# Startup reordering of the K/V phase (VectorE and TensorE) and a reshaped kernel tail with a deferred final projection

A Trainium2 kernel in raw Bass for eight cores, reviewed for correctness before it was run.

## The reference

~~~python
import numpy as np
import jax
import jax.numpy as jnp
def _softmax(x, axis=-1):
    return jax.nn.softmax(x, axis=axis)
def _gelu(x):
    return jax.nn.gelu(x, approximate=True)
def _silu(x):
    return jax.nn.silu(x)
def _sigmoid(x):
    return jax.nn.sigmoid(x)
def _layernorm(x, axis=-1, eps=1e-5):
    m = jnp.mean(x, axis=axis, keepdims=True)
    v = jnp.var(x, axis=axis, keepdims=True)
    return (x - m) / jnp.sqrt(v + eps)
def _scatter_add(tgt, idx, src, axis=0):
    return tgt.at[idx].add(src)
def _segment_sum(src, seg, n):
    return jax.ops.segment_sum(src, seg, n)
kernel_name = 'mk_seq_preln_d1_jaxref_1024_80472a'
def setup_inputs(seed: int = 0):
    np.random.seed(seed)
    _w = jnp.asarray
    def _L0_attn_setup():
        import jax, jax.numpy as jnp
        import numpy as np
        B, S, D, H, DH, FF = (4, 4096, 1024, 16, 64, 4096)
        EPS = 1e-06
        def _layer_norm(x, g, b):
            m = jnp.mean(x, axis=-1, keepdims=True)
            v = jnp.mean(jnp.square(x - m), axis=-1, keepdims=True)
            return (x - m) * jax.lax.rsqrt(v + 1e-05) * g + b
        key = jax.random.key(seed)
        ks = jax.random.split(key, 8)
        s = 0.02
        return {'src': jax.random.normal(ks[0], (B, S, D), dtype=jnp.float32), 'Wq': jax.random.normal(ks[1], (D, H * DH), dtype=jnp.float32) * s, 'bq': jnp.zeros((H * DH,), jnp.float32), 'Wk': jax.random.normal(ks[2], (D, H * DH), dtype=jnp.float32) * s, 'bk': jnp.zeros((H * DH,), jnp.float32), 'Wv': jax.random.normal(ks[3], (D, H * DH), dtype=jnp.float32) * s, 'bv': jnp.zeros((H * DH,), jnp.float32), 'Wo': jax.random.normal(ks[4], (H * DH, D), dtype=jnp.float32) * s, 'bo': jnp.zeros((D,), jnp.float32), 'W1': jax.random.normal(ks[5], (D, FF), dtype=jnp.float32) * s, 'b1': jnp.zeros((FF,), jnp.float32), 'W2': jax.random.normal(ks[6], (FF, D), dtype=jnp.float32) * s, 'b2': jnp.zeros((D,), jnp.float32), 'g1': jnp.ones((D,), jnp.float32), 'be1': jnp.zeros((D,), jnp.float32), 'g2': jnp.ones((D,), jnp.float32), 'be2': jnp.zeros((D,), jnp.float32)}
    _L0_attn_in = _L0_attn_setup()
    def _L0_ffn_setup():
        import jax, jax.numpy as jnp
        import numpy as np
        R = 64
        key = jax.random.key(seed)
        k1, k2, k3 = jax.random.split(key, 3)
        B, S, D_IN, D_OUT = (8, 4096, 1024, 1024)
        x = jax.random.normal(k1, (B, S, D_IN), dtype=jnp.float32)
        weight = jax.random.normal(k2, (D_OUT, D_IN), dtype=jnp.float32) * (1.0 / np.sqrt(D_IN))
        disha = jax.random.normal(k3, (R, D_OUT), dtype=jnp.float32) * 0.01
        return {'x': x, 'weight': weight, 'disha': disha}
    _L0_ffn_in = _L0_ffn_setup()
    _d = {
        "L0_attn_src": _L0_attn_in["src"],
        "L0_attn_Wq": _L0_attn_in["Wq"],
        "L0_attn_bq": _L0_attn_in["bq"],
        "L0_attn_Wk": _L0_attn_in["Wk"],
        "L0_attn_bk": _L0_attn_in["bk"],
        "L0_attn_Wv": _L0_attn_in["Wv"],
        "L0_attn_bv": _L0_attn_in["bv"],
        "L0_attn_Wo": _L0_attn_in["Wo"],
        "L0_attn_bo": _L0_attn_in["bo"],
        "L0_attn_W1": _L0_attn_in["W1"],
        "L0_attn_b1": _L0_attn_in["b1"],
        "L0_attn_W2": _L0_attn_in["W2"],
        "L0_attn_b2": _L0_attn_in["b2"],
        "L0_attn_g1": _L0_attn_in["g1"],
        "L0_attn_be1": _L0_attn_in["be1"],
        "L0_attn_g2": _L0_attn_in["g2"],
        "L0_attn_be2": _L0_attn_in["be2"],
        "L0_ffn_weight": _L0_ffn_in["weight"],
        "L0_ffn_disha": _L0_ffn_in["disha"],
    }
    _x0 = _d["L0_attn_src"]
    _d["L0_attn_src"] = jax.random.normal(jax.random.fold_in(jax.random.key(seed), 1), (8, 4096, 1024), dtype=_x0.dtype)
    del _x0
    return _d
def reference(L0_attn_src, L0_attn_Wq, L0_attn_bq, L0_attn_Wk, L0_attn_bk, L0_attn_Wv, L0_attn_bv, L0_attn_Wo, L0_attn_bo, L0_attn_W1, L0_attn_b1, L0_attn_W2, L0_attn_b2, L0_attn_g1, L0_attn_be1, L0_attn_g2, L0_attn_be2, L0_ffn_weight, L0_ffn_disha):
    def _L0_attn_ref(src, Wq, bq, Wk, bk, Wv, bv, Wo, bo, W1, b1, W2, b2, g1, be1, g2, be2):
        import jax, jax.numpy as jnp
        import numpy as np
        B, S, D, H, DH, FF = (4, 4096, 1024, 16, 64, 4096)
        EPS = 1e-06
        def _layer_norm(x, g, b):
            m = jnp.mean(x, axis=-1, keepdims=True)
            v = jnp.mean(jnp.square(x - m), axis=-1, keepdims=True)
            return (x - m) * jax.lax.rsqrt(v + 1e-05) * g + b
        b, s = (src.shape[0], src.shape[1])
        q = (src @ Wq + bq).reshape(b, s, H, DH)
        k = (src @ Wk + bk).reshape(b, s, H, DH)
        v = (src @ Wv + bv).reshape(b, s, H, DH)
        Q = jax.nn.elu(q) + 1.0
        K = jax.nn.elu(k) + 1.0
        KV = jnp.einsum('bshd,bshm->bhdm', K, v)
        Z = 1.0 / (jnp.einsum('bshd,bhd->bsh', Q, K.sum(axis=1)) + EPS)
        o = jnp.einsum('bshd,bhdm,bsh->bshm', Q, KV, Z).reshape(b, s, H * DH)
        attn_out = o @ Wo + bo
        x = _layer_norm(src + attn_out, g1, be1)
        y = jax.nn.gelu(x @ W1 + b1, approximate=False) @ W2 + b2
        return _layer_norm(x + y, g2, be2)
    def _L0_ffn_ref(x, weight, disha):
        import jax, jax.numpy as jnp
        import numpy as np
        R = 64
        result = jnp.einsum('bsd,od->bso', x, weight)
        r = disha.shape[0]
        pooled = x.reshape(*x.shape[:-1], x.shape[-1] // r, r).sum(axis=-2)
        return result + pooled @ disha
    x = L0_attn_src
    x = x + _L0_attn_ref(_layernorm(x, axis=-1), L0_attn_Wq, L0_attn_bq, L0_attn_Wk, L0_attn_bk, L0_attn_Wv, L0_attn_bv, L0_attn_Wo, L0_attn_bo, L0_attn_W1, L0_attn_b1, L0_attn_W2, L0_attn_b2, L0_attn_g1, L0_attn_be1, L0_attn_g2, L0_attn_be2)
    x = x + _L0_ffn_ref(_layernorm(x, axis=-1), L0_ffn_weight, L0_ffn_disha)
    return x
~~~

## The kernel before

This version passed the check below.

Parts that the change does not touch are left out, as marked.

~~~python
import contextlib
import numpy as np
import ml_dtypes
import concourse.bass as bass
import concourse.mybir as mybir
from concourse.bass_utils import run_bass_kernel_spmd
F32 = mybir.dt.float32
BF16 = mybir.dt.bfloat16
U8 = mybir.dt.uint8
AF = mybir.ActivationFunctionType
ALU = mybir.AluOpType
S, D, P, T, H, DH, FF = 4096, 1024, 128, 32, 16, 64, 4096
NCH = D // P
NFCH = FF // P
NSUP = T // 2
NG = T // 4
HALF = 512
EPS_LN = 1e-5
EPS_Z = 1e-6
BF = np.dtype(ml_dtypes.bfloat16)
def build_nc():
    nc = bass.Bass("TRN2", target_bir_lowering=False, dynamic_dma_scratch_size=2048)
    x_d = nc.dram_tensor("x", [S, D], F32, kind="ExternalInput").ap()
    wq_d = nc.dram_tensor("Wq", [D, D], F32, kind="ExternalInput").ap()
    wk_d = nc.dram_tensor("Wk", [D, D], F32, kind="ExternalInput").ap()
    wv_d = nc.dram_tensor("Wv", [D, D], F32, kind="ExternalInput").ap()
    wo_d = nc.dram_tensor("Wo", [D, D], F32, kind="ExternalInput").ap()
    w1_d = nc.dram_tensor("W1", [D, FF], F32, kind="ExternalInput").ap()
    w2_d = nc.dram_tensor("W2", [FF, D], F32, kind="ExternalInput").ap()
    wf_d = nc.dram_tensor("WfT", [D, D], F32, kind="ExternalInput").ap()
    dsh_d = nc.dram_tensor("disha2", [P, D], F32, kind="ExternalInput").ap()
    bqc_d = nc.dram_tensor("bqc", [P, NCH], F32, kind="ExternalInput").ap()
    bvc_d = nc.dram_tensor("bvc", [P, NCH], F32, kind="ExternalInput").ap()
    b1_d = nc.dram_tensor("b1c", [P, NFCH], F32, kind="ExternalInput").ap()
    bkb_d = nc.dram_tensor("bkr", [P, D], F32, kind="ExternalInput").ap()
    bob_d = nc.dram_tensor("bor", [P, D], F32, kind="ExternalInput").ap()
    b2b_d = nc.dram_tensor("b2r", [P, D], F32, kind="ExternalInput").ap()
    g1_d = nc.dram_tensor("g1r", [P, D], F32, kind="ExternalInput").ap()
    be1_d = nc.dram_tensor("be1r", [P, D], F32, kind="ExternalInput").ap()
    g2_d = nc.dram_tensor("g2r", [P, D], F32, kind="ExternalInput").ap()
    be2_d = nc.dram_tensor("be2r", [P, D], F32, kind="ExternalInput").ap()
    idb_d = nc.dram_tensor("identb", [P, P], BF16, kind="ExternalInput").ap()
    one_d = nc.dram_tensor("onesb", [P, P], BF16, kind="ExternalInput").ap()
    out_d = nc.dram_tensor("out", [S, D], F32, kind="ExternalOutput").ap()
    qt_d = nc.dram_tensor("qt_s", [NSUP, P, 2, NCH, P], BF16, kind="Internal").ap()
    xb_d = nc.dram_tensor("xb_s", [T, P, D], F32, kind="Internal").ap()
    ARENA = 227072
    es = contextlib.ExitStack()
    with es:
        arena = es.enter_context(nc.sbuf_tensor("arena", [P, ARENA], U8))
# ... lines 51 to 53 left out
        def VB(off, n):
            return av[:, off:off + 2 * n].bitcast(BF16)
        def chunks(v):
            return v.rearrange("p (c s) -> p c s", c=NCH)
        w2_v = [VB(2048 * c, D) for c in range(NFCH)]
        REG = [65536 + 16384 * r for r in range(6)]
# ... lines 60 to 66 left out
        W = 163840
# ... lines 68 to 92 left out
        g2b = VF(W + 36864, D)
        dsh2 = g2b
        x1T = [chunks(VB(W + 45056, NCH * 256)), chunks(VB(W + 40960, NCH * 256))]
        hT = [VB(W + 49152 + 512 * k, 256) for k in range(3)]
        qs = VB(W + 51200, 2 * D).rearrange("p (u c s) -> p u c s", u=2, c=NCH)
        qs1 = VB(W + 20480, 2 * D).rearrange("p (u c s) -> p u c s", u=2, c=NCH)
        nT = chunks(VB(W + 55296, D))
        b2b = VB(W + 32768, D)
        ksb = VB(W + 59392, D).rearrange("p (c s) -> p c s", c=NCH)
        kvz = VB(W + 55296, D)
        hL = [VB(b + 512 * k, 256) for b in (W + 45056, W + 51200, W + 57344) for k in range(8)]
        nbL = [nb, b2b]
        nTL = [nT, chunks(VB(W + 24576, D))]
        o = W + 61440
        identb = VB(o, P)
        onesb = VB(o + 256, P)
        b1c = VF(o + 512, NFCH)
        mrc = VF(o + 640, 2 * T).rearrange("p (k t) -> p k t", k=2)
        m0c, r0c = VF(o + 640, T), VF(o + 768, T)
        nm0c = VF(o + 896, T)
        bqc, bq1c = VF(o + 1024, NCH), VF(o + 1056, NCH)
        bvc, kscol = VF(o + 1088, NCH), VF(o + 1120, NCH)
        bnst = [VF(o + 1152 + 48 * k, 12).rearrange("p (k n) -> p k n", k=2) for k in range(6)]
        mvu = [VF(o + 1440 + 8 * k, 2) for k in range(2)]
        mvt = [VF(o + 1456 + 8 * k, 2) for k in range(2)]
# ... lines 118 to 125 left out
        psY = es.enter_context(nc.psum_tensor("psY", [P, 2048], F32))
        psH = es.enter_context(nc.psum_tensor("psH", [P, 1024], F32))
        psS = es.enter_context(nc.psum_tensor("psS", [P, 1024], F32))
# ... lines 129 to 136 left out
        def sema(name):
            return es.enter_context(nc.semaphore(name))
# ... lines 139 to 174 left out
                                               sema("b_b2"), sema("b_tx"), sema("b_xT"))
        b_den, b_de, b_rc, b_qh = sema("b_den"), sema("b_de"), sema("b_rc"), sema("b_qh")
        b_u, b_bnu, b_mvu, b_ru, b_gu, b_xa = (sema("b_u"), sema("b_bnu"), sema("b_mvu"),
                                               sema("b_ru"), sema("b_gu"), sema("b_xa"))
        b_bnx, b_mvx, b_rx, b_n, b_tn, b_nT, b_wf, b_o = (
            sema("b_bnx"), sema("b_mvx"), sema("b_rx"), sema("b_n"), sema("b_tn"), sema("b_nT"),
            sema("b_wf"), sema("b_o"))
        e_cen, e_tn, e_nT, s_oe = sema("e_cen"), sema("e_tn"), sema("e_nT"), sema("oe_out")
        b_ws, b_et, b_eu, b_ex = sema("b_ws"), sema("b_et"), sema("b_eu"), sema("b_ex")
        def home(j, sub):
            return slot[2 * (j % 3) + sub]
        def side(j):
            return slot[2 * ((j + 2) % 3) + 1]
        def ring(j, k):
            if j == 1:
                return VF(W + (55296, 34816)[k % 2], HALF)
            return slot[2 * (j % 3) + 1][:, HALF * (k % 2):HALF * (k % 2 + 1)]
        def qbuf(j):
            return qs1 if j == 1 else qs
        def k_bank(t):
            return [psK, psV, psH.ap(), psK][t] if t < 4 else psK
        def v_bank(t):
            return [psV, psH.ap(), psK, psV][t] if t < 4 else psV
        QL = NCH * NG - 10
        q_last = [sbank[0], ybank[2], ybank[3]]
# ... lines 200 to 281 left out
        def pool_a(gp):
            def k_sum(t):
# ... lines 284 to 286 left out
                else:
                    gp.wait_ge(a_ks, t)
                    gp.tensor_tensor(kacc[:, :], kacc[:, :], k_buf(t)[:, :],
                                     ALU.add).then_inc(a_ks, 1)
            def w2_load(c):
                gp.dma_start(w2_v[c][:, :], w2_d[c * P:(c + 1) * P, :]).then_inc(s_w2, 16)
            def w_load(t):
                if t == 20:
# ... lines 295 to 308 left out
            for w in range(NCH):
                gp.dma_start(wv_v[:, w, :], wv_d[w * P:(w + 1) * P, :]).then_inc(s_wv[w], 16)
            gp.wait_ge(s_wv[1], 16)
            for w in range(NCH):
# ... lines 313 to 322 left out
        def q_exp(sc, n):
# ... lines 324 to 328 left out
            sc.activation(zq[n % 2][:, :], q_bank(n), AF.Identity,
                          bias=bq1c[:, c:c + 1]).then_inc(a_qe, 1)
        def q_store(eng, g, h):
            eng.wait_ge(a_qt, NCH * g + 4 * (h + 1))
# ... lines 333 to 335 left out
        def act_a(sc):
            def rstd(t):
                sc.wait_ge(a_var, t + 1)
                sc.activation(r0c[:, t:t + 1], r0c[:, t:t + 1], AF.Ln, bias=EPS_LN).then_inc(a_ln, 1)
                sc.wait_ge(a_ln, t + 1)
                sc.activation(r0c[:, t:t + 1], r0c[:, t:t + 1], AF.Exp,
                              scale=-0.5).then_inc(a_rstd, 1)
            def k_exp(t):
                sc.wait_ge(a_z, t + 1)
                if t >= 4:
                    sc.wait_ge(a_kb, t)
                elif t >= 2:
                    sc.wait_ge(a_kb, t - 1)
                sc.activation(e_buf(t)[:, :], z_buf(t)[:, :], AF.Exp, bias=-1.0).then_inc(a_ke, 1)
            def v_out(t):
                sc.wait_ge(a_v, t + 1)
                if t >= 2:
                    sc.wait_ge(a_kv, t - 1)
                sc.activation(vbf[t % 2][:, :], v_bank(t), AF.Copy).then_inc(a_vb, 1)
            def evac(t):
                g, lo = t // 4, (t % 4) * P
                sc.wait_ge(a_tr, t + 1)
                sc.activation(srcT[g % 3][:, :, lo:lo + P], chunks(psT), AF.Copy).then_inc(a_ev, 1)
            sc.dma_start(bkrow, bkb_d[0:1, :]).then_inc(s_bk, 16)
            sc.dma_start(identb[:, :], idb_d).then_inc(s_id, 16)
            sc.dma_start(bqc[:, :], bqc_d).then_inc(s_const, 16)
            sc.wait_ge(a_mem, 3)
            sc.activation(rx[0][:, :], ec[:, :], AF.Exp)
            rstd(0)
            rstd(1)
            evac(0)
            evac(1)
            rstd(2)
            evac(2)
            rstd(3)
            evac(3)
            for t in range(4):
# ... lines 373 to 422 left out
        def dve_a(v):
            def stats(t):
                p = t % 2
                x_done(v, t)
# ... lines 427 to 432 left out
            def norm(t):
# ... lines 434 to 438 left out
                v.tensor_scalar(srcbf[t % 2][:, :], x_buf(t)[:, :], m0c[:, t:t + 1],
                                r0c[:, t:t + 1], ALU.subtract, ALU.mult).then_inc(a_src, 1)
            def x_be2(t):
                if t == 0:
                    v.wait_ge(s_be2, 16)
# ... lines 444 to 447 left out
                v.tensor_tensor(xbst[:, :] if t >= 8 else x_buf(t)[:, :], x_buf(t)[:, :],
                                be2b[:, :], ALU.add).then_inc(a_xb, 1)
            def k_in(t):
                v.wait_ge(a_k, t + 1)
                if t >= 4:
# ... lines 453 to 455 left out
                elif t == 0:
                    v.wait_ge(a_mem, 6)
                v.tensor_tensor(z_buf(t)[:, :], k_bank(t), bk1b[:, :], ALU.add).then_inc(a_z, 1)
            def k_out(t):
                v.wait_ge(a_ke, t + 1)
                k_free(v, t, a_kv)
# ... lines 462 to 464 left out
            v.memset(onerow, 1.0).then_inc(a_one, 1)
            v.memset(ec[:, 0:1], EPS_LN).then_inc(a_mem, 1)
            v.memset(km1[:, 0:1], -1.0).then_inc(a_mem, 1)
            v.memset(kez[:, 0:1], EPS_Z).then_inc(a_mem, 1)
# ... lines 469 to 474 left out
            v.wait_ge(s_const, 16)
            v.tensor_scalar(bk1b[:, :], psH[:, :], 1.0, None, ALU.add).then_inc(a_mem, 1)
            v.tensor_scalar(bq1c[:, :], bqc[:, :], 1.0, None, ALU.add).then_inc(a_mem, 1)
            stats(2)
            norm(2)
            stats(3)
            norm(3)
            k_in(0)
            k_in(1)
            k_out(0)
            k_in(2)
            k_out(1)
            k_in(3)
            stats(4)
            norm(4)
            k_out(2)
            k_out(3)
            stats(5)
            norm(5)
            for t in range(4):
                x_be2(t)
            stats(6)
            norm(6)
            for t in range(4, T):
                if 5 <= t < T - 2:
                    norm(t + 2)
                k_in(t)
                k_out(t)
                for n in q_slots(t)[0]:
                    q_out(v, n)
                if t == T - 2:
                    last_prep(v)
                if t + 3 < T:
                    stats(t + 3)
                if 6 <= t < T - 2:
                    x_be2(t + 2)
                for n in q_slots(t)[1]:
                    q_out(v, n)
                if t in (4, 5):
                    x_be2(2 * t - 4)
                    x_be2(2 * t - 3)
        def q_proj(te, n):
            g, c = n // NCH, n % NCH
            if n in (QL + 1, QL + 2):
                te.wait_ge(a_vb, T)
            elif n >= QL + 3:
                te.wait_ge(a_qe, n - 2)
            elif n >= 2:
                te.wait_ge(a_qe, n - 1)
            elif n == 1:
                te.wait_ge(a_ev, 6)
            for w in range(NCH):
                ii = te.matmul(q_bank(n), wq_v[:, w, c * P:(c + 1) * P], srcT[g % 3][:, w, :],
                               start=(w == 0), stop=(w == NCH - 1))
            ii.then_inc(a_q, 1)
        def kv_sum(te, t):
            te.wait_ge(a_kb, t + 1)
            te.wait_ge(a_vb, t + 1)
            for c in range(NCH):
                ii = te.matmul(psH[:, c * P:(c + 1) * P], vbf[t % 2][:, c * P:(c + 1) * P],
# ... lines 535 to 537 left out
        def pe_a(te):
            def src_tr(t):
# ... lines 540 to 542 left out
                else:
                    te.wait_ge(s_id, 16)
                for c in range(NCH):
                    ii = te.transpose(psT[:, c * P:(c + 1) * P],
                                      srcbf[t % 2][:, c * P:(c + 1) * P], identb[:, :])
                ii.then_inc(a_tr, 1)
            def proj(t, ps, wgt, done):
                lo = (t % 4) * P
                for w in range(NCH):
# ... lines 552 to 597 left out
            te.wait_ge(a_z, 3)
            for w in range(NCH):
                te.wait_ge(s_wv[w], 16)
                part(0, w, v_bank(0), wv_v, a_v)
                part(1, w, v_bank(1), wv_v, a_v)
                if w == 3:
                    te.wait_ge(a_z, 4)
                    for u in range(3):
                        part(2, u, v_bank(2), wv_v, a_v)
                if w >= 3:
                    part(2, w, v_bank(2), wv_v, a_v)
            src_tr(4)
            te.wait_ge(a_vb, 2)
            kv_sum(te, 0)
            proj(3, v_bank(3), wv_v, a_v)
            kv_sum(te, 1)
            src_tr(5)
            te.wait_ge(a_ev, 5)
            te.wait_ge(a_vb, 3)
            proj(4, psK, wk_v, a_k)
            kv_sum(te, 2)
            te.wait_ge(a_vb, 4)
            proj(4, psV, wv_v, a_v)
            kv_sum(te, 3)
            for t in range(5, T):
                if t >= 6:
                    te.wait_ge(s_tr[t % 2], 16 * (t // 2 - 2))
# ... lines 625 to 630 left out
                for n in q_slots(t)[0]:
                    q_proj(te, n)
                te.wait_ge(a_vb, t)
                proj(t, psV, wv_v, a_v)
                for n in q_slots(t)[1]:
# ... lines 636 to 640 left out
        def src_norm(sc, j, sub):
            t = 2 * j + sub
            sc.wait_ge(s_xs[sub], 16 * (j + 1))
            sc.activation(home(j, sub)[:, :], home(j, sub)[:, :], AF.Identity,
                          bias=nm0c[:, t:t + 1], scale=r0c[:, t:t + 1]).then_inc(b_src, 1)
        def bo_add(gp, j, sub):
            gp.wait_ge(b_src, 2 * j + sub + 1)
            gp.tensor_tensor(home(j, sub)[:, :], home(j, sub)[:, :], bob[:, :],
                             ALU.add).then_inc(b_bo, 1)
        def attn(te, j, sub, nh, bank):
            for c in range(NCH):
# ... lines 652 to 655 left out
        def t_add(v, j, sub, nh, bank):
            half = home(j, sub)[:, nh * HALF:(nh + 1) * HALF]
            v.wait_ge(b_at, 4 * j + 2 * sub + nh + 1)
            v.wait_ge(b_bo, 2 * j + sub + 1)
            v.tensor_tensor(half, bank, half, ALU.add).then_inc(b_t, 1)
        def t_stats(v, j, sub):
            n = 2 * j + sub + 1
            v.wait_ge(b_t, 2 * n)
            v.bn_stats(bnst[sub][:, 0, :], home(j, sub)[:, 0:512])
            v.bn_stats(bnst[sub][:, 1, :], home(j, sub)[:, 512:1024]).then_inc(b_bnt, 1)
            v.wait_ge(b_bnt, n)
            v.bn_aggr(mvt[sub][:, :], bnst[sub][:, :, :]).then_inc(b_mvt, 1)
        def t_rstd(gp, j, sub):
            gp.wait_ge(b_mvt, 2 * j + sub + 1)
            gp.tensor_scalar(rt[sub][:, :], mvt[sub][:, 1:2], EPS_LN, None,
                             ALU.add).then_inc(b_et, 1)
            gp.wait_ge(b_et, 2 * j + sub + 1)
            gp.tensor_tensor(rt[sub][:, :], rt[sub][:, :], mhc[:, :], ALU.pow).then_inc(b_rt, 1)
        def x1(v, j, sub):
            n, hm = 2 * j + sub + 1, home(j, sub)
# ... lines 676 to 680 left out
            v.scalar_tensor_tensor(hm[:, :], hm[:, :], rt[sub][:, 0:1], be1b[:, :], ALU.mult,
                                   ALU.add).then_inc(b_x1, 1)
        def x1_cast(sc, j, sub):
            sc.wait_ge(b_x1, 2 * j + sub + 1)
            if j >= 2:
                if sub == 1:
# ... lines 687 to 689 left out
            elif 2 * j + sub >= 1:
                sc.wait_ge(b_tx, 2 * j + sub)
                if j == 1:
                    sc.wait_ge(b_qh, 4)
            sc.activation(nb[:, :], home(j, sub)[:, :], AF.Copy).then_inc(b_x1b, 1)
        def b2_add(gp, j, sub):
            gp.wait_ge(b_x1b, 2 * j + sub + 1)
            gp.wait_ge(b_x1, 2 * j + sub + 1)
            gp.tensor_tensor(home(j, sub)[:, :], home(j, sub)[:, :], b2b[:, :],
                             ALU.add).then_inc(b_b2, 1)
        def x1_turn(sy, j, sub):
            sy.wait_ge(b_x1b, 2 * j + sub + 1)
            sy.wait_ge(b_h, NFCH * (j - 1))
            sy.dma_start_transpose(x1T[j % 2][:, :, sub * P:(sub + 1) * P], nb[:, :]
                                   ).then_inc(s_tx[sub], 16)
        def n_turn(sy, j, sub):
            sy.wait_ge(b_n, 2 * j + sub + 1)
            if 4 * j + 2 * sub > 0:
                sy.wait_ge(b_wf, 4 * j + 2 * sub)
            sy.dma_start_transpose(nT[:, :, :], nb[:, :]).then_inc(s_tn[sub], 16)
        def x1_tr(te, j, sub, bank):
            te.wait_ge(b_x1b, 2 * j + sub + 1)
# ... lines 712 to 730 left out
        def den_out(sc, j, k, bank):
# ... lines 732 to 734 left out
            elif j >= 3:
                sc.wait_ge(s_out[1], 16 * (j - 2))
            sc.activation(ring(j, k), bank, AF.Identity, bias=EPS_Z).then_inc(b_de, 1)
        def q_hat(v, j, k, z, done):
            pair = qbuf(j)[:, :, 2 * k:2 * k + 2, :].rearrange("p u c s -> p c u s")
# ... lines 740 to 749 left out
        def u_add(v, j, k):
            half = home(j, k // 2)[:, (k % 2) * HALF:(k % 2 + 1) * HALF]
            v.wait_ge(b_yd, 4 * j + k + 1)
            v.wait_ge(b_b2, 2 * j + k // 2 + 1)
            v.tensor_tensor(half, ybank[k], half, ALU.add).then_inc(b_u, 1)
        def u_stats(v, j, sub):
            n = 2 * j + sub + 1
            v.wait_ge(b_u, 2 * n)
            v.bn_stats(bnst[2 + sub][:, 0, :], home(j, sub)[:, 0:512])
            v.bn_stats(bnst[2 + sub][:, 1, :], home(j, sub)[:, 512:1024]).then_inc(b_bnu, 1)
            v.wait_ge(b_bnu, n)
            v.bn_aggr(mvu[sub][:, :], bnst[2 + sub][:, :, :]).then_inc(b_mvu, 1)
        def u_rstd(gp, j, sub):
            gp.wait_ge(b_mvu, 2 * j + sub + 1)
            gp.tensor_scalar(ru[sub][:, :], mvu[sub][:, 1:2], EPS_LN, None,
                             ALU.add).then_inc(b_eu, 1)
            gp.wait_ge(b_eu, 2 * j + sub + 1)
            gp.tensor_tensor(ru[sub][:, :], ru[sub][:, :], mhc[:, :], ALU.pow).then_inc(b_ru, 1)
        def u_gain(v, j, sub):
            hm = home(j, sub)
            if j == 0 and sub == 0:
                v.wait_ge(s_g2, 16)
            v.wait_ge(b_mvu, 2 * j + sub + 1)
            v.scalar_tensor_tensor(hm[:, :], hm[:, :], mvu[sub][:, 0:1], g2b[:, :], ALU.subtract,
                                   ALU.mult).then_inc(b_gu, 1)
        def xa(v, j, sub):
            n, hm = 2 * j + sub + 1, home(j, sub)
            v.wait_ge(b_gu, n)
            v.wait_ge(b_ru, n)
            v.wait_ge(s_xb, 16 * n)
            v.scalar_tensor_tensor(hm[:, :], hm[:, :], ru[sub][:, 0:1], side(j)[:, :], ALU.mult,
# ... lines 781 to 820 left out
        M_ACT = [0, 2, 4, 6, 8, 12]
        M_DVE = [j for j in range(2 * NCH) if j not in M_ACT]
# ... lines 823 to 921 left out
        def dve_f(v):
# ... lines 923 to 940 left out
            for r in range(2):
                x, y = r * DH, (r + 1) * DH
                v.wait_ge(f_kv, r + 1)
                v.tensor_tensor(kzp[x:y, :, x:y], kvp[x:y, :, x:y], ztmp[x:y, :, x:y],
                                ALU.add).then_inc(f_kvz, 1)
            v.wait_ge(f_ks, 1)
            v.tensor_copy(kscol[:, :], ps_ks).then_inc(f_kc, 1)
# ... lines 948 to 989 left out
            v.scalar_tensor_tensor(nb[:, :], hm[:, :], rt[1][:, 0:1], be1b[:, :], ALU.mult,
                                   ALU.add).then_inc(b_x1b, 1)
            q_out(v, QL + 7)
            q_out(v, QL + 8)
            v.wait_ge(b_tx, 2)
            v.tensor_copy(x1T[0][:, :, P:2 * P], chunks(hbf)).then_inc(b_xT, 1)
            q_out(v, QL + 9)
            v.scalar_tensor_tensor(hm[:, :], hm[:, :], rt[1][:, 0:1], be1b[:, :], ALU.mult,
                                   ALU.add).then_inc(b_x1, 1)
        def pe_f(te):
            def m_proj(j):
# ... lines 1001 to 1076 left out
        def sync_b(sy, i):
# ... lines 1078 to 1086 left out
            else:
                sy.wait_ge(b_xa, 2 * i - 1)
                xb_in(sy, i - 1, 1)
                n_turn(sy, i - 1, 0)
                if i + 1 < NSUP:
                    sy.wait_ge(b_xa, 2 * i)
                    x_in(sy, i + 1, 1)
                n_turn(sy, i - 1, 1)
                if i + 2 < NSUP:
                    sy.wait_ge(b_at, 4 * (i + 2))
                    q_in(sy, i + 2)
                if i + 1 < NSUP:
                    x1_turn(sy, i + 1, 0)
                o_store(sy, i - 1, 0)
                o_store(sy, i - 1, 1)
                if i + 1 < NSUP:
                    x1_turn(sy, i + 1, 1)
            if i + 2 < NSUP:
                if i >= 1:
                    sy.wait_ge(s_out[0], 16 * i)
                x_in(sy, i + 2, 0)
                sy.wait_ge(b_qh, 4 * (i + 2))
            else:
                sy.wait_ge(s_out[1], 16 * i)
            xb_in(sy, i, 0)
        def pool_b(gp, i):
            def w_sum(h):
                c, lo = h // 2, HALF * (h % 2)
                gp.wait_ge(s_wf[h % 2], 16 * (h // 2 + 1))
                if h == 0:
                    gp.wait_ge(s_dsh, 16)
                gp.tensor_tensor(wf_v[:, c, lo:lo + HALF], zring[h % 2], dsh2[:, lo:lo + HALF],
                                 ALU.add).then_inc(b_ws, 1)
            if i == 0:
                bo_add(gp, 1, 0)
                for h in range(8):
# ... lines 1123 to 1154 left out
        LAST = NSUP - 1
        EARLY = NFCH - len(hL)
# ... lines 1157 to 1161 left out
        def act_b(sc, i):
            pre, post, far = i + 1 < NSUP, i >= 1, i + 2 < NSUP
            for c in range(NFCH):
# ... lines 1165 to 1171 left out
                if n >= 3 and n < NFCH * LAST + EARLY:
                    if c == 2:
                        sc.wait_ge(b_yd, 4 * i)
                    else:
                        sc.wait_ge(b_y, y_done(n - 3))
                sc.activation(h_buf(n)[:, :], hbank[n % 2], AF.Gelu,
                              bias=b1c[:, c:c + 1]).then_inc(b_g, 1)
                if c == 13 and pre and post:
                    src_norm(sc, i + 1, 1)
# ... lines 1181 to 1202 left out
        def dve_b(v, i):
# ... lines 1204 to 1223 left out
            if pre:
                x1(v, i + 1, 0)
            if post:
                xa(v, i - 1, 1)
                n_norm(v, i - 1, 1)
                o_add(v, i - 1, 0, 0, sbank[0])
                o_add(v, i - 1, 0, 1, sbank[1])
            if pre:
                t_add(v, i + 1, 1, 0, sbank[0])
                t_add(v, i + 1, 1, 1, sbank[1])
                t_stats(v, i + 1, 1)
                x1(v, i + 1, 1)
            if post:
                o_add(v, i - 1, 1, 0, sbank[0])
                o_add(v, i - 1, 1, 1, sbank[1])
            if far:
                for k in range(4):
                    q_scale(v, i + 2, k)
        def y_step(te, n):
            i, c = n // NFCH, n % NFCH
            te.wait_ge(b_g, n + 1)
            if n == 0:
                te.wait_ge(s_w2, 16 * (NFCH - 1))
                te.wait_ge(a_qe, NCH * NG)
            if n == NFCH - 1:
                te.wait_ge(s_w2b, 16)
            for k in range(2 if n >= NFCH * LAST + EARLY else 4):
                if c == 0 and i >= 1:
                    te.wait_ge(b_u, 4 * (i - 1) + k + 1)
                ii = te.matmul(ybank[k], h_buf(n)[:, (k // 2) * P:(k // 2 + 1) * P],
                               w2_v[c][:, (k % 2) * HALF:(k % 2 + 1) * HALF], start=(c == 0),
                               stop=(c == NFCH - 1))
                if c == NFCH - 1:
                    ii.then_inc(b_yd, 1)
            if c < NFCH - 1:
                ii.then_inc(b_y, 1)
        def pe_b(te, i):
            pre, post, far = i + 1 < NSUP, i >= 1, i + 2 < NSUP
            for c in range(NFCH):
# ... lines 1263 to 1290 left out
                if c == 12 and post:
                    if pre:
                        te.wait_ge(b_t, 4 * (i + 1) + 1)
                    else:
                        te.wait_ge(b_o, 4 * (i - 2) + 3)
                    if i == 1:
                        te.wait_ge(b_ws, 16)
                    final(te, i - 1, 0, 0, sbank[0])
                if c == 13 and post:
                    if pre:
                        te.wait_ge(b_t, 4 * (i + 1) + 2)
                    else:
                        te.wait_ge(b_o, 4 * (i - 2) + 4)
                    final(te, i - 1, 0, 1, sbank[1])
                if c == (14 if post else 15) and pre:
                    if post:
                        te.wait_ge(b_o, 4 * (i - 1) + 1)
                    else:
                        te.wait_ge(b_t, 4 * (i + 1) + 1)
                    attn(te, i + 1, 1, 0, sbank[0])
                if c == (15 if post else 16) and pre:
                    if post:
                        te.wait_ge(b_o, 4 * (i - 1) + 2)
                    else:
                        te.wait_ge(b_t, 4 * (i + 1) + 2)
                    attn(te, i + 1, 1, 1, sbank[1])
                if c == 16 and post:
                    if pre:
                        te.wait_ge(b_t, 4 * (i + 1) + 3)
                    else:
                        te.wait_ge(b_o, 4 * (i - 1) + 1)
                    final(te, i - 1, 1, 0, sbank[0])
                if c == 17 and post:
                    if pre:
                        te.wait_ge(b_t, 4 * (i + 1) + 4)
                    else:
                        te.wait_ge(b_o, 4 * (i - 1) + 2)
                    final(te, i - 1, 1, 1, sbank[1])
                if c == 19 and not post:
                    te.wait_ge(b_t, 4 * (i + 1) + 3)
                    x1_tr(te, 1, 0, sbf[0])
                if c == (20 if post else 21) and far:
                    te.wait_ge(s_q, 16 * (i + 2))
                    if post:
                        te.wait_ge(b_o, 4 * (i - 1) + 3)
                    else:
                        te.wait_ge(b_xT, 3)
                    den(te, i + 2, 0, sbank[0], b_den)
                if c == (21 if post else 22) and far:
                    if post:
                        te.wait_ge(b_o, 4 * (i - 1) + 4)
                    else:
                        te.wait_ge(b_t, 4 * (i + 1) + 4)
                    den(te, i + 2, 1, sbank[1], b_den)
                if c == 24 and not post:
# ... lines 1346 to 1348 left out
                    te.wait_ge(b_de, 4 * (i + 1) + 1)
                    den(te, i + 2, 2, sbank[0], b_den)
                if c == (25 if post else 26) and far:
                    if post:
                        te.wait_ge(b_de, 4 * (i + 1) + 2)
                    else:
                        te.wait_ge(b_xT, 4)
                    den(te, i + 2, 3, sbank[1], b_den)
        eF = [[psH[:, 0:512], psH[:, 512:1024]], [ybank[0], ybank[1]]]
        def sync_e(sy):
            sy.wait_ge(b_xa, 2 * LAST + 1)
            xb_in(sy, LAST, 1)
            o_store(sy, LAST, 0)
            sy.wait_ge(b_o, 4 * LAST + 3)
            sy.dma_start(out_d[(T - 1) * P:T * P, 0:HALF], home(LAST, 1)[:, 0:HALF]
                         ).then_inc(s_out[1], 16)
            sy.wait_ge(s_out[0], 16 * NSUP)
            sy.wait_ge(s_out[1], 16 * NSUP)
            sy.wait_ge(s_oe, 16)
        def pool_e(gp):
            for sub in range(2):
                u_rstd(gp, LAST, sub)
                x_rstd(gp, LAST, sub)
        def act_e(sc):
            for sub in range(2):
                for nh in range(2):
                    sc.wait_ge(e_tn, 2 * sub + nh + 1)
                    if nh == 0:
                        sc.wait_ge(b_wf, 4 * LAST)
                    sc.activation(nTL[sub][:, 4 * nh:4 * nh + 4, :],
                                  sbf[nh][:, 0:HALF].rearrange("p (c s) -> p c s", c=4),
                                  AF.Copy).then_inc(e_nT, 1)
            sc.wait_ge(b_o, 4 * LAST + 4)
            sc.dma_start(out_d[(T - 1) * P:T * P, HALF:D], home(LAST, 1)[:, HALF:D]
                         ).then_inc(s_oe, 16)
        def dve_e(v):
            def sums(sub):
                n, hm = 2 * LAST + sub + 1, home(LAST, sub)
                for nh in range(2):
                    u_add(v, LAST, 2 * sub + nh)
                    v.wait_ge(b_u, 4 * LAST + 2 * sub + nh + 1)
                    ii = v.bn_stats(bnst[2 + sub][:, nh, :], hm[:, nh * HALF:(nh + 1) * HALF])
                ii.then_inc(b_bnu, 1)
                v.wait_ge(b_bnu, n)
                v.bn_aggr(mvu[sub][:, :], bnst[2 + sub][:, :, :]).then_inc(b_mvu, 1)
            def centre(sub):
                v.wait_ge(b_mvx, 2 * LAST + sub + 1)
                if sub == 0:
                    v.wait_ge(s_tn[1], 16 * LAST)
                for nh in range(2):
                    v.tensor_scalar(nbL[sub][:, nh * HALF:(nh + 1) * HALF],
                                    home(LAST, sub)[:, nh * HALF:(nh + 1) * HALF],
                                    mvx[sub][:, 0:1], None, ALU.subtract).then_inc(e_cen, 1)
            def scaled(sub):
                for nh in range(2):
                    half = home(LAST, sub)[:, nh * HALF:(nh + 1) * HALF]
                    v.wait_ge(b_wf, 4 * LAST + 2 * sub + nh + 1)
                    if nh == 0:
                        v.wait_ge(b_rx, 2 * LAST + sub + 1)
                    v.scalar_tensor_tensor(half, eF[sub][nh], rx[sub][:, 0:1], half, ALU.mult,
                                           ALU.add).then_inc(b_o, 1)
            for sub in range(2):
                sums(sub)
                u_gain(v, LAST, sub)
                xa(v, LAST, sub)
                centre(sub)
            for sub in range(2):
                scaled(sub)
        def pe_e(te):
            y_step(te, NFCH * NSUP - 1)
            for k in (2, 3):
                for c in range(EARLY, NFCH):
                    ii = te.matmul(ybank[k], hL[c - EARLY][:, P:2 * P],
                                   w2_v[c][:, (k % 2) * HALF:(k % 2 + 1) * HALF], start=False,
                                   stop=(c == NFCH - 1))
                ii.then_inc(b_yd, 1)
            for sub in range(2):
                for nh in range(2):
                    te.wait_ge(e_cen, 2 * sub + nh + 1)
                    if sub == 1:
                        te.wait_ge(e_nT, nh + 1)
                    elif nh == 0:
                        te.wait_ge(b_o, 4 * LAST)
                    for c in range(4):
                        ii = te.transpose(sbf[nh][:, c * P:(c + 1) * P],
                                          nbL[sub][:, nh * HALF + c * P:nh * HALF + (c + 1) * P],
                                          identb[:, :])
                    ii.then_inc(e_tn, 1)
                if sub == 1:
                    te.wait_ge(b_u, 4 * LAST + 2)
                for nc4 in range(2):
                    te.wait_ge(e_nT, 2 * sub + nc4 + 1)
                    for nh in range(2):
                        for c in range(4 * nc4, 4 * nc4 + 4):
                            ii = te.matmul(eF[sub][nh], nTL[sub][:, c, :],
                                           wf_v[:, c, nh * HALF:(nh + 1) * HALF],
                                           start=(c == 0), stop=(c == NCH - 1))
                        if nc4 == 1:
                            ii.then_inc(b_wf, 1)
        with nc.Block("main", no_gpsimd_drain=True) as blk:
            @blk.sync
            def _(sy):
                sync_a(sy)
                sync_f(sy)
                for i in range(NSUP):
                    sync_b(sy, i)
                sync_e(sy)
            @blk.gpsimd
            def _(gp):
                pool_a(gp)
                pool_f(gp)
                for i in range(NSUP):
# ... lines 1461 to 1484 left out
def kernel(**inputs):
    x = np.asarray(inputs["L0_attn_src"], dtype=np.float32)
    B = x.shape[0]
# ... lines 1488 to 1515 left out
~~~

## The change

The change shortens both ends of the kernel. At startup it starts the fourth V projection as soon as its PSUM bank is free, and handles K tile 4 earlier on VectorE by spreading the `x_be2` additions around it. At the end it defers the last projection of tile 29 into the tail, where it fills TensorE while the last supertile is normalised. ScalarE takes over `u_rstd` of the last supertile, and `nTL[0]` and `side(15)` move so that `nT` and `home(14, 1)` stay live.

~~~diff
--- before.py
+++ after.py
@@ -101,9 +101,9 @@
         ksb = VB(W + 59392, D).rearrange("p (c s) -> p c s", c=NCH)
         kvz = VB(W + 55296, D)
         hL = [VB(b + 512 * k, 256) for b in (W + 45056, W + 51200, W + 57344) for k in range(8)]
         nbL = [nb, b2b]
-        nTL = [nT, chunks(VB(W + 24576, D))]
+        nTL = [chunks(VB(W + 28672, D)), chunks(VB(W + 24576, D))]
         o = W + 61440
         identb = VB(o, P)
         onesb = VB(o + 256, P)
         b1c = VF(o + 512, NFCH)
@@ -183,8 +183,10 @@
         b_ws, b_et, b_eu, b_ex = sema("b_ws"), sema("b_et"), sema("b_eu"), sema("b_ex")
         def home(j, sub):
             return slot[2 * (j % 3) + sub]
         def side(j):
+            if j == NSUP - 1:
+                return slot[2 * ((j + 1) % 3) + 1]
             return slot[2 * ((j + 2) % 3) + 1]
         def ring(j, k):
             if j == 1:
                 return VF(W + (55296, 34816)[k % 2], HALF)
@@ -355,10 +357,10 @@
             def evac(t):
                 g, lo = t // 4, (t % 4) * P
                 sc.wait_ge(a_tr, t + 1)
                 sc.activation(srcT[g % 3][:, :, lo:lo + P], chunks(psT), AF.Copy).then_inc(a_ev, 1)
+            sc.dma_start(identb[:, :], idb_d).then_inc(s_id, 16)
             sc.dma_start(bkrow, bkb_d[0:1, :]).then_inc(s_bk, 16)
-            sc.dma_start(identb[:, :], idb_d).then_inc(s_id, 16)
             sc.dma_start(bqc[:, :], bqc_d).then_inc(s_const, 16)
             sc.wait_ge(a_mem, 3)
             sc.activation(rx[0][:, :], ec[:, :], AF.Exp)
             rstd(0)
@@ -490,14 +492,21 @@
             k_out(2)
             k_out(3)
             stats(5)
             norm(5)
-            for t in range(4):
-                x_be2(t)
+            k_in(4)
+            x_be2(0)
+            x_be2(1)
+            k_out(4)
             stats(6)
             norm(6)
-            for t in range(4, T):
-                if 5 <= t < T - 2:
+            x_be2(2)
+            x_be2(3)
+            stats(7)
+            x_be2(4)
+            x_be2(5)
+            for t in range(5, T):
+                if t < T - 2:
                     norm(t + 2)
                 k_in(t)
                 k_out(t)
                 for n in q_slots(t)[0]:
@@ -509,11 +518,11 @@
                 if 6 <= t < T - 2:
                     x_be2(t + 2)
                 for n in q_slots(t)[1]:
                     q_out(v, n)
-                if t in (4, 5):
-                    x_be2(2 * t - 4)
-                    x_be2(2 * t - 3)
+                if t == 5:
+                    x_be2(6)
+                    x_be2(7)
         def q_proj(te, n):
             g, c = n // NCH, n % NCH
             if n in (QL + 1, QL + 2):
                 te.wait_ge(a_vb, T)
@@ -606,11 +615,11 @@
                         part(2, u, v_bank(2), wv_v, a_v)
                 if w >= 3:
                     part(2, w, v_bank(2), wv_v, a_v)
             src_tr(4)
-            te.wait_ge(a_vb, 2)
+            te.wait_ge(a_vb, 1)
+            proj(3, v_bank(3), wv_v, a_v)
             kv_sum(te, 0)
-            proj(3, v_bank(3), wv_v, a_v)
             kv_sum(te, 1)
             src_tr(5)
             te.wait_ge(a_ev, 5)
             te.wait_ge(a_vb, 3)
@@ -1097,18 +1106,21 @@
                     q_in(sy, i + 2)
                 if i + 1 < NSUP:
                     x1_turn(sy, i + 1, 0)
                 o_store(sy, i - 1, 0)
-                o_store(sy, i - 1, 1)
+                if i + 1 < NSUP:
+                    o_store(sy, i - 1, 1)
                 if i + 1 < NSUP:
                     x1_turn(sy, i + 1, 1)
             if i + 2 < NSUP:
                 if i >= 1:
                     sy.wait_ge(s_out[0], 16 * i)
                 x_in(sy, i + 2, 0)
                 sy.wait_ge(b_qh, 4 * (i + 2))
+            elif i + 1 < NSUP:
+                sy.wait_ge(s_out[1], 16 * i)
             else:
-                sy.wait_ge(s_out[1], 16 * i)
+                sy.wait_ge(s_out[1], 16 * (i - 1))
             xb_in(sy, i, 0)
         def pool_b(gp, i):
             def w_sum(h):
                 c, lo = h // 2, HALF * (h % 2)
@@ -1232,9 +1244,9 @@
                 t_add(v, i + 1, 1, 0, sbank[0])
                 t_add(v, i + 1, 1, 1, sbank[1])
                 t_stats(v, i + 1, 1)
                 x1(v, i + 1, 1)
-            if post:
+            if post and pre:
                 o_add(v, i - 1, 1, 0, sbank[0])
                 o_add(v, i - 1, 1, 1, sbank[1])
             if far:
                 for k in range(4):
@@ -1313,19 +1325,13 @@
                         te.wait_ge(b_o, 4 * (i - 1) + 2)
                     else:
                         te.wait_ge(b_t, 4 * (i + 1) + 2)
                     attn(te, i + 1, 1, 1, sbank[1])
-                if c == 16 and post:
-                    if pre:
-                        te.wait_ge(b_t, 4 * (i + 1) + 3)
-                    else:
-                        te.wait_ge(b_o, 4 * (i - 1) + 1)
+                if c == 16 and post and pre:
+                    te.wait_ge(b_t, 4 * (i + 1) + 3)
                     final(te, i - 1, 1, 0, sbank[0])
-                if c == 17 and post:
-                    if pre:
-                        te.wait_ge(b_t, 4 * (i + 1) + 4)
-                    else:
-                        te.wait_ge(b_o, 4 * (i - 1) + 2)
+                if c == 17 and post and pre:
+                    te.wait_ge(b_t, 4 * (i + 1) + 4)
                     final(te, i - 1, 1, 1, sbank[1])
                 if c == 19 and not post:
                     te.wait_ge(b_t, 4 * (i + 1) + 3)
                     x1_tr(te, 1, 0, sbf[0])
@@ -1357,25 +1363,38 @@
         eF = [[psH[:, 0:512], psH[:, 512:1024]], [ybank[0], ybank[1]]]
         def sync_e(sy):
             sy.wait_ge(b_xa, 2 * LAST + 1)
             xb_in(sy, LAST, 1)
-            o_store(sy, LAST, 0)
+            sy.wait_ge(b_o, 4 * LAST)
+            sy.dma_start(out_d[(T - 2) * P:(T - 1) * P, :], home(LAST, 0)[:, :]
+                         ).then_inc(s_out[0], 16)
+            sy.wait_ge(b_o, 4 * LAST + 2)
+            sy.dma_start(out_d[(T - 3) * P:(T - 2) * P, :], home(LAST - 1, 1)[:, :]
+                         ).then_inc(s_out[1], 16)
             sy.wait_ge(b_o, 4 * LAST + 3)
             sy.dma_start(out_d[(T - 1) * P:T * P, 0:HALF], home(LAST, 1)[:, 0:HALF]
                          ).then_inc(s_out[1], 16)
             sy.wait_ge(s_out[0], 16 * NSUP)
             sy.wait_ge(s_out[1], 16 * NSUP)
             sy.wait_ge(s_oe, 16)
         def pool_e(gp):
             for sub in range(2):
-                u_rstd(gp, LAST, sub)
                 x_rstd(gp, LAST, sub)
         def act_e(sc):
+            def rstd(sub):
+                n = 2 * LAST + sub + 1
+                sc.wait_ge(b_mvu, n)
+                sc.activation(ru[sub][:, :], mvu[sub][:, 1:2], AF.Ln, bias=EPS_LN).then_inc(b_eu, 1)
+                sc.wait_ge(b_eu, n)
+                sc.activation(ru[sub][:, :], ru[sub][:, :], AF.Exp, scale=-0.5).then_inc(b_ru, 1)
+            sc.wait_ge(b_x1, 2 * LAST + 1)
+            sc.activation(rt[0][:, :], ec[:, :], AF.Exp)
+            rstd(0)
             for sub in range(2):
+                if sub == 1:
+                    rstd(1)
                 for nh in range(2):
                     sc.wait_ge(e_tn, 2 * sub + nh + 1)
-                    if nh == 0:
-                        sc.wait_ge(b_wf, 4 * LAST)
                     sc.activation(nTL[sub][:, 4 * nh:4 * nh + 4, :],
                                   sbf[nh][:, 0:HALF].rearrange("p (c s) -> p c s", c=4),
                                   AF.Copy).then_inc(e_nT, 1)
             sc.wait_ge(b_o, 4 * LAST + 4)
@@ -1401,9 +1420,9 @@
                                     mvx[sub][:, 0:1], None, ALU.subtract).then_inc(e_cen, 1)
             def scaled(sub):
                 for nh in range(2):
                     half = home(LAST, sub)[:, nh * HALF:(nh + 1) * HALF]
-                    v.wait_ge(b_wf, 4 * LAST + 2 * sub + nh + 1)
+                    v.wait_ge(b_wf, 4 * LAST - 2 + 4 * sub + nh + 1)
                     if nh == 0:
                         v.wait_ge(b_rx, 2 * LAST + sub + 1)
                     v.scalar_tensor_tensor(half, eF[sub][nh], rx[sub][:, 0:1], half, ALU.mult,
                                            ALU.add).then_inc(b_o, 1)
@@ -1411,32 +1430,28 @@
                 sums(sub)
                 u_gain(v, LAST, sub)
                 xa(v, LAST, sub)
                 centre(sub)
-            for sub in range(2):
-                scaled(sub)
+            scaled(0)
+            for nh in range(2):
+                half = home(LAST - 1, 1)[:, nh * HALF:(nh + 1) * HALF]
+                v.wait_ge(b_wf, 4 * LAST + nh + 1)
+                v.tensor_tensor(half, ybank[2 + nh], half, ALU.add).then_inc(b_o, 1)
+            scaled(1)
         def pe_e(te):
-            y_step(te, NFCH * NSUP - 1)
-            for k in (2, 3):
-                for c in range(EARLY, NFCH):
-                    ii = te.matmul(ybank[k], hL[c - EARLY][:, P:2 * P],
-                                   w2_v[c][:, (k % 2) * HALF:(k % 2 + 1) * HALF], start=False,
-                                   stop=(c == NFCH - 1))
-                ii.then_inc(b_yd, 1)
-            for sub in range(2):
+            def turn(sub):
                 for nh in range(2):
                     te.wait_ge(e_cen, 2 * sub + nh + 1)
                     if sub == 1:
                         te.wait_ge(e_nT, nh + 1)
-                    elif nh == 0:
-                        te.wait_ge(b_o, 4 * LAST)
+                    else:
+                        te.wait_ge(b_o, 4 * LAST - 2)
                     for c in range(4):
                         ii = te.transpose(sbf[nh][:, c * P:(c + 1) * P],
                                           nbL[sub][:, nh * HALF + c * P:nh * HALF + (c + 1) * P],
                                           identb[:, :])
                     ii.then_inc(e_tn, 1)
-                if sub == 1:
-                    te.wait_ge(b_u, 4 * LAST + 2)
+            def last(sub):
                 for nc4 in range(2):
                     te.wait_ge(e_nT, 2 * sub + nc4 + 1)
                     for nh in range(2):
                         for c in range(4 * nc4, 4 * nc4 + 4):
@@ -1444,8 +1459,23 @@
                                            wf_v[:, c, nh * HALF:(nh + 1) * HALF],
                                            start=(c == 0), stop=(c == NCH - 1))
                         if nc4 == 1:
                             ii.then_inc(b_wf, 1)
+            y_step(te, NFCH * NSUP - 1)
+            for k in (2, 3):
+                for c in range(EARLY, NFCH):
+                    ii = te.matmul(ybank[k], hL[c - EARLY][:, P:2 * P],
+                                   w2_v[c][:, (k % 2) * HALF:(k % 2 + 1) * HALF], start=False,
+                                   stop=(c == NFCH - 1))
+                ii.then_inc(b_yd, 1)
+            turn(0)
+            last(0)
+            te.wait_ge(b_u, 4 * LAST + 3)
+            final(te, LAST - 1, 1, 0, ybank[2])
+            turn(1)
+            te.wait_ge(b_u, 4 * LAST + 4)
+            final(te, LAST - 1, 1, 1, ybank[3])
+            last(1)
         with nc.Block("main", no_gpsimd_drain=True) as blk:
             @blk.sync
             def _(sy):
                 sync_a(sy)
~~~

## The check

The check is the build for the chip, then a run in the instruction-level simulator with its race detector on. The run must end, and the outputs must be finite and agree with the reference within bounds. The ways it can end:

A. it passes
B. a data race: two accesses to the same memory (SBUF, PSUM or DRAM) that nothing orders, a PSUM bank conflict among them
C. a semaphore race: a wait that different increments can meet, or an increment or clear that is not ordered with a wait and can change what the wait sees
D. deadlock or hang: instructions wait on each other for ever, whether the build finds the cycle, the simulator stops, or the run times out
E. NaN or inf turns up in an output or on the way
F. wrong values: finite, but they differ from the reference by more than the check allows
G. a read of memory that was never written or still holds another tile's data, or an access out of bounds
H. the build refuses the kernel: no space, an operand or instruction that the hardware rules do not allow, or a check of the builder such as low-precision accumulation
I. the chip stops the program with an error

## The review, before the run

**Startup, PSUM `psH` (least trust).** `v_bank` is `[psV, psH.ap(), psK, psV]`, so V of tile 1 lies in all of `psH`. ScalarE's `v_out(1)` reads it there and raises `a_vb` to 2.

`kv_sum(te, 0)` writes all eight 128-column blocks of `psH`. The old code had `te.wait_ge(a_vb, 2)` in front of it. The new code has `te.wait_ge(a_vb, 1)`, then `proj(3, v_bank(3), ...)`, then `kv_sum(te, 0)`.
- The value 1 is right for `proj(3)`: it writes `psV`, which `v_out(0)` frees.
- `kv_sum(0)` itself waits only for `a_kb >= 1` and `a_vb >= 1`. Neither covers `v_out(1)`.
- `src_tr(4)` leads back to ScalarE through `norm(4)` and `rstd(4)`. That would order the pair only if `rstd(4)` stood after `v_out(1)` in the omitted ScalarE code. This is unlikely, because VectorE wants `norm(4)` before `k_out(2)`.
- `proj(3)` gives time (16 matmuls) but no ordering.

A TensorE write and a ScalarE read of the same two banks are therefore unordered. `kv_sum(1)` waits for 2, which is too late.

**Startup, VectorE against ScalarE.** The old VectorE order was `stats(6)`, `norm(6)`, `k_in(4)`, `k_out(4)`.
- `norm(6)` multiplies by `r0c[:, 6]`, so it must wait for `rstd(6)`. `k_exp(4)` waits for `a_z >= 5`, which `k_in(4)` gives.
- For the old version to end, ScalarE must issue `rstd(6)` before `k_exp(4)`. The change does not touch that order.
- The new VectorE order has `k_out(4)`, waiting for `a_ke >= 5`, ahead of `stats(6)`.
- ScalarE stands at `rstd(6)` wanting `a_var >= 7` while only 6 have been given. VectorE wants `k_exp(4)`, which lies behind it.

This is a cycle. It is reached only after `proj(4, psK)`, which TensorE issues after `kv_sum(0)`. The unordered `psH` access therefore comes earlier in the run. A detector that reports only at the end would show the hang instead.

**Other startup moves.** `x_be2` keeps the order 0 to 7 and each call follows its own `norm`. Dropping t=4 from the VectorE loop loses no `q_out` if `q_slots(4)` is empty, which the TensorE loop starting at 5 supports. The identity and bias loads use separate semaphores.

**Tail counts.**
- `b_wf` is 58 after the loop. `last(0)` gives 59 and 60, the deferred `final` calls 61 and 62, and `last(1)` 63 and 64. `scaled` waits for 59/60 and 63/64, and the deferred adds for 61/62.
- `b_o` runs 58, 60, 62, 64 and agrees with the stores.
- `s_out[0]` and `s_out[1]` both reach 16·16.

**Tail buffers.**
- `side(15)` becomes slot 3, which is also `side(14)` and `home(13, 1)`. `xb_in(15, 0)` follows `n_turn(14, 1)`, whose `b_n >= 30` comes after `xa(14, 1)`, and it waits for `s_out[1]` 16·14. This is safe.
- `home(14, 1)` is slot 5 and nothing else now writes it.
- `nT` stays live for the deferred `final`; `hL` does not overlap it. `nTL[0]` at `W + 28672` probably covers layer-norm constants that are dead by then; their definition is not visible.
- `ybank[2]` and `ybank[3]` are reused after `b_u` 63 and 64, which also cover `ybank[0]` and `ybank[1]` for `last(1)`.
- `sbf` is reused after `b_o` 58, the last `sbank` reads.

**ScalarE rstd in the tail.** `b_mvu >= 31` follows `xa(14, 1)`, which waited for Pool's `b_ru` 30, so the two sources of `b_eu` and `b_ru` are ordered. The warm-up write to `rt[0]` waits for `b_x1 >= 31`, its last reader. The tail has no cycle between ScalarE, VectorE and TensorE.

**Numerics.** Ln and Exp replace pow with the same epsilon, as phase A already does.

Chances: A 0.03, B 0.50, C 0.01, D 0.42, E 0.005, F 0.01, G 0.015, H 0.005, I 0.005.

Forecast: B

## The result

The version failed with a data race.

~~~text
PsumBankConflict: PSUM bank conflict (core 0): PE WRITE(psH) and the earlier Activation READ(psH) both use PSUM bank 4, partitions 0-31, and nothing orders them: the earlier instruction is Activation instruction #24 and engine PE is only synchronized with Activation instructions through #23. Two engines may not access one 2048-byte PSUM bank within the same 32-partition quadrant at the same time, reads included and whether or not their bytes overlap (here partitions 0-127 on Activation and 0-127 on PE): the bank is one single-ported RAM per partition and the hardware does not arbitrate. On trn2 the NEFF runs to completion and NRT reports TRAINIUM_NC_ERROR_TYPE_PSUM_COLLISION (NRT_EXEC_COMPLETED_WITH_ERR, code 1004), a colliding read can return corrupted data and a colliding Activation or DVE write is mostly dropped; measured for every pairing of a PE write, an Activation read or write and a DVE read or write in one block, clean across quadrants and across banks. Order the two with a semaphore wait, or put them on different banks. (neuron-cc's scheduler fences such pairs, in a pass concourse does not run; Tile serializes the accesses to each PSUM bank.)
Prior Instruction I-1522 : ACT Activation out=[dt.bfloat16@arena_set+97280:[[113536, 128], [1, 1024]]] in=[dt.float32@psH_set:[[1024, 128], [1, 1024]], 0, 1, 0] func=ActivationFunctionType.Copy  update:S[a_vb]++1
Current Instruction I-6681 :  PE Matmult out=[dt.float32@psH_set:[[1024, 128], [1, 128]]] in=[dt.bfloat16@arena_set+94208:[[113536, 128], [1, 128]], dt.bfloat16@arena_set+96256:[[113536, 128], [1, 128]]] start_tensor_calc=True stop_tensor_calc=False tile_size=(128, 128) tile_position=(0, 0) 
~~~

## The repair

A later version passed the same check. Against the failing version:

~~~diff
--- before.py
+++ after.py
@@ -488,23 +488,23 @@
             k_out(1)
             k_in(3)
             stats(4)
             norm(4)
             k_out(2)
             k_out(3)
             stats(5)
             norm(5)
             k_in(4)
+            stats(6)
+            norm(6)
+            k_out(4)
             x_be2(0)
             x_be2(1)
-            k_out(4)
-            stats(6)
-            norm(6)
             x_be2(2)
             x_be2(3)
             stats(7)
             x_be2(4)
             x_be2(5)
             for t in range(5, T):
                 if t < T - 2:
                     norm(t + 2)
                 k_in(t)
@@ -612,18 +612,19 @@
                 if w == 3:
                     te.wait_ge(a_z, 4)
                     for u in range(3):
                         part(2, u, v_bank(2), wv_v, a_v)
                 if w >= 3:
                     part(2, w, v_bank(2), wv_v, a_v)
             src_tr(4)
             te.wait_ge(a_vb, 1)
             proj(3, v_bank(3), wv_v, a_v)
+            te.wait_ge(a_vb, 2)
             kv_sum(te, 0)
             kv_sum(te, 1)
             src_tr(5)
             te.wait_ge(a_ev, 5)
             te.wait_ge(a_vb, 3)
             proj(4, psK, wk_v, a_k)
             kv_sum(te, 2)
             te.wait_ge(a_vb, 4)
             proj(4, psV, wv_v, a_v)
~~~

## Which parts matter

Each of these was run through the same check:

- only the part of the repair at lines 497 to 501 (from `x_be2(0)`) of the failing version: failed with a data race, as before
- only the part of the repair at lines 621 to 621 (from `kv_sum(te, 0)`) of the failing version: deadlocked ("DeadlockException: Deadlock detected! / simulate(): machine quiescent with 5 timeline(s) still parked — deadlock: /   core 0 I-1537: parked on SemWait { wait: SyncWait { sync_type: semaphore, id: 165, ant_name: Some("a_var"), wait_mode: sem_ge_imm, wait_value: Some(7), wait_reg: None }, receive_overhead_ns: 4 }")

## Why

**The race.** Tile 1's V projection lies in `psH`: `v_bank` returns `[psV, psH.ap(), psK, psV][t]` for t < 4. ScalarE's `v_out(1)` reads all of it with `sc.activation(vbf[t % 2][:, :], v_bank(t), AF.Copy).then_inc(a_vb, 1)`, and its completion raises `a_vb` from 1 to 2.

`kv_sum(te, 0)` writes `psH[:, c * P:(c + 1) * P]`. Before the change, `te.wait_ge(a_vb, 2)` stood in front of it. The change lowered that wait to 1 and put `proj(3, v_bank(3), wv_v, a_v)` between the two.

The value 1 is enough for `proj(3)`, which writes `psV`, the region that `v_out(0)` frees. It is not enough for `kv_sum(0)`, whose own visible waits are `a_kb >= t + 1` and `a_vb >= t + 1`, both 1 at t = 0. `kv_sum(1)` waits for 2, but it comes later.

The message fits. The prior instruction is a ScalarE Copy that updates `a_vb`, reading 1024 columns of `psH`; only `v_out(1)` among the printed code does that. The later one is a TensorE write of 128 columns at the start of `psH`. With `psY` filling banks 0 to 3, that is bank 4. "Synchronized with Activation instructions through #23" is one short of #24, as a wait for 1 in place of 2 would give if `v_out(0)` is #23; that part of ScalarE's code is left out.

**A second fault behind it.** With only the repaired TensorE wait, the run deadlocked, with an instruction parked on `a_var` for 7.
- The printed waiter is `rstd(6)`: `sc.wait_ge(a_var, t + 1)`.
- In VectorE order, `k_out(4)` stands before `stats(6)`, and `k_out(4)` waits for `a_ke` to reach 5, which `k_exp(4)` gives.
- ScalarE's own order there is left out, but the version before the change, which passed, settles it. There VectorE ran `norm(6)`, which uses `r0c` of tile 6, before `k_in(4)`, whose `a_z` increment `k_exp(4)` needs. So `rstd(6)` stands before `k_exp(4)`, and the change left that order alone.

ScalarE therefore waits at `rstd(6)` for `stats(6)`, while VectorE waits at `k_out(4)` for `k_exp(4)`, which lies behind `rstd(6)`. That the `a_var` increment belongs to `stats` is inferred, since its lines are left out.

**The repair.** The added `te.wait_ge(a_vb, 2)` before `kv_sum(te, 0)` removes the race. It holds the write until the read has completed, so it is a cure, and `proj(3)` still starts after the wait for 1. Moving `stats(6)` and `norm(6)` ahead of `k_out(4)` breaks the cycle: `a_var` reaches 7 without waiting for `k_exp(4)`.

Both parts are needed. The VectorE part alone raced as before; the TensorE part alone deadlocked; together they passed.

The tail, `side`, `nTL`, the DMA order and the Ln/Exp work are untouched by the repair and passed with it, so they have no part in the failure. Not settled: whether moving `stats(6)` alone would end the deadlock, and whether `x_be2(0)` and `x_be2(1)` had to fall behind `k_out(4)`; not run. What the other four parked timelines waited for is not shown.

## On a chip

Yes, it can do harm: the Trainium skill, in "PSUM — Partial Sum Buffer", says that a TensorE write and a ScalarE read of one bank and quadrant at once are not arbitrated, the run ends with status 1004, and the read mostly returns wrong data, here V of tile 1. Whether the two overlap depends on timing, since the matmuls of `proj(3)` run in between; no chip run is shown. The deadlock behind it rests on the code and the simulator run and depends on engine order, so it would be expected to hang a chip too, in which case this version would not reach an end with status 1004; not run.

## The review in hindsight

The review was right on the letter and the place. The deciding step was to take the lowered wait and ask which of the two following writers it still served: "Neither covers `v_out(1)`", with `psV` safe for `proj(3)` and `psH` not safe for `kv_sum(0)`. It also closed the excuse that the matmuls in between help: "`proj(3)` gives time (16 matmuls) but no ordering."

It found the second fault as well, the `rstd(6)` and `k_out(4)` cycle. It recovered the ScalarE order that is left out from the fact that the version before the change ended. The run of the TensorE part alone confirmed it.

One weak point is that the choice between the two was left nearly even, 0.50 against 0.42, on the remark "A detector that reports only at the end would show the hang instead." The review's own observation that the cycle is reached only after `proj(4, psK)`, which follows `kv_sum(0)` on TensorE, already favoured the race.

## What to carry to other kernels

When work is moved across a semaphore wait and the wait is lowered to suit it, list every later instruction that relied on the old value and find the wait that now covers each one's buffer. Matmuls in between give time but no ordering, and an access to a PSUM bank must be ordered, directly or through a chain of waits, after the earlier accesses of other engines to the same bank and quadrant, reads included.
When one engine's program is reordered, walk the partner engine's unchanged order against it: a wait moved ahead of work that the partner needs before it can satisfy that wait closes a cycle.
After a first fault is found, keep looking; here each half of the repair alone still failed, one with the race and one with a deadlock.
